# Second expert layer computed transposed, copied through SBUF and turned back on the tensor engine

A Trainium2 kernel in raw Bass, reviewed for correctness before it was run.

## The reference

~~~python
import numpy as np
import jax
import jax.numpy as jnp
def _softmax(x, axis=-1):
    return jax.nn.softmax(x, axis=axis)
def _gelu(x):
    return jax.nn.gelu(x, approximate=True)
def _silu(x):
    return jax.nn.silu(x)
def _sigmoid(x):
    return jax.nn.sigmoid(x)
def _layernorm(x, axis=-1, eps=1e-05):
    m = jnp.mean(x, axis=axis, keepdims=True)
    v = jnp.var(x, axis=axis, keepdims=True)
    return (x - m) / jnp.sqrt(v + eps)
def _scatter_add(tgt, idx, src, axis=0):
    return tgt.at[idx].add(src)
def _segment_sum(src, seg, n):
    return jax.ops.segment_sum(src, seg, n)
kernel_name = 'mk_adj_ffn_d1_adj_r2_fab8eb'
def setup_inputs(seed: int=0):
    np.random.seed(seed)
    _w = jnp.asarray
    def _rec_inputs():
        import jax
        import jax.numpy as jnp
        _gk = jax.random.key(seed)
        x = -0.001003 + 1 * jax.random.normal(jax.random.fold_in(_gk, 1), (4096, 128), jnp.float32)
        _w = (1.0 + jnp.arange(4096, dtype=jnp.float32)) ** (-0.5)
        _w = _w / _w.mean()
        _pij = jnp.clip(0.00390625 * _w[:, None] * _w[None, :], 0.0, 1.0)
        _a = jax.random.uniform(jax.random.fold_in(_gk, 2), (4096, 4096)) < _pij
        _af = _a.astype(jnp.float32)
        _af = _af * jax.random.uniform(jax.random.fold_in(_gk, 3), (4096, 4096), jnp.float32, 0.05, 0.999999)
        adj = _af
        return (x, adj)
    x, adj = _rec_inputs()
    def _L0_gnn_setup():
        import jax, jax.numpy as jnp
        import numpy as np
        N = 3072
        HID = 128
        T = 350
        DENSITY = 0.05
        key = jax.random.key(seed)
        k1, k2, k3, k4, k5, k6 = jax.random.split(key, 6)
        h = jax.random.normal(k1, (N, HID), dtype=jnp.float32)
        a = jax.random.uniform(k2, (N, N), dtype=jnp.float32)
        mask = jax.random.uniform(k3, (N, N)) < DENSITY
        adj = jnp.where(mask, a, 0.0)
        simlar = jax.random.normal(k4, (N, N), dtype=jnp.float32)
        s = 1.0 / np.sqrt(HID)
        W_proj = jax.random.uniform(k5, (HID, HID), minval=-s, maxval=s, dtype=jnp.float32)
        b_proj = jnp.zeros((HID,), dtype=jnp.float32)
        W_gcn = jax.random.uniform(k6, (HID, HID), minval=-s, maxval=s, dtype=jnp.float32)
        b_gcn = jnp.zeros((HID,), dtype=jnp.float32)
        return {'h': h, 'adj': adj, 'simlar': simlar, 'W_proj': W_proj, 'b_proj': b_proj, 'W_gcn': W_gcn, 'b_gcn': b_gcn}
    _L0_gnn_all = _L0_gnn_setup()
    _L0_gnn_in = {k: v for k, v in _L0_gnn_all.items() if k in ('W_proj', 'b_proj', 'W_gcn', 'b_gcn')}
    del _L0_gnn_all
    def _L0_ffn_setup():
        import jax, jax.numpy as jnp
        import numpy as np
        B, S, D, H, E, K = (8, 4096, 128, 512, 8, 2)
        key = jax.random.key(seed)
        ks = jax.random.split(key, 7)
        s_in = 1.0 / np.sqrt(D)
        s_hid = 1.0 / np.sqrt(H)
        return {'x': jax.random.normal(ks[0], (B, S, D), dtype=jnp.float32), 'Wg': jax.random.uniform(ks[1], (E, D), jnp.float32, -s_in, s_in), 'bg': jax.random.uniform(ks[2], (E,), jnp.float32, -s_in, s_in), 'W1': jax.random.uniform(ks[3], (E, H, D), jnp.float32, -s_in, s_in), 'b1': jax.random.uniform(ks[4], (E, H), jnp.float32, -s_in, s_in), 'W2': jax.random.uniform(ks[5], (E, D, H), jnp.float32, -s_hid, s_hid), 'b2': jax.random.uniform(ks[6], (E, D), jnp.float32, -s_hid, s_hid)}
    _L0_ffn_all = _L0_ffn_setup()
    _L0_ffn_in = {k: v for k, v in _L0_ffn_all.items() if k in ('Wg', 'bg', 'W1', 'b1', 'W2', 'b2')}
    del _L0_ffn_all
    return {'x': x, 'adj': adj, 'L0_gnn_W_proj': _L0_gnn_in['W_proj'], 'L0_gnn_b_proj': _L0_gnn_in['b_proj'], 'L0_gnn_W_gcn': _L0_gnn_in['W_gcn'], 'L0_gnn_b_gcn': _L0_gnn_in['b_gcn'], 'L0_ffn_Wg': _L0_ffn_in['Wg'], 'L0_ffn_bg': _L0_ffn_in['bg'], 'L0_ffn_W1': _L0_ffn_in['W1'], 'L0_ffn_b1': _L0_ffn_in['b1'], 'L0_ffn_W2': _L0_ffn_in['W2'], 'L0_ffn_b2': _L0_ffn_in['b2']}
def reference(x, adj, L0_gnn_W_proj, L0_gnn_b_proj, L0_gnn_W_gcn, L0_gnn_b_gcn, L0_ffn_Wg, L0_ffn_bg, L0_ffn_W1, L0_ffn_b1, L0_ffn_W2, L0_ffn_b2):
    import jax
    import jax.numpy as jnp
    def _L0_gnn_ref(h, adj, simlar, W_proj, b_proj, W_gcn, b_gcn):
        import jax, jax.numpy as jnp
        import numpy as np
        N = 3072
        HID = 128
        T = 350
        DENSITY = 0.05
        sim = jnp.tanh(adj * simlar)
        filt = sim * (adj > 0).astype(sim.dtype)
        vals, idx = jax.lax.top_k(filt, T)
        nnz = jnp.sum(filt != 0, axis=1)
        keep = jnp.arange(T)[None, :] < nnz[:, None]
        rows = jnp.arange(filt.shape[0])[:, None]
        new_adj = jnp.zeros_like(filt).at[rows, idx].set(jnp.where(keep, vals, 0.0))
        h2 = jnp.tanh(h @ W_proj + b_proj)
        feat = jax.nn.relu(new_adj @ (h2 @ W_gcn) + b_gcn)
        return feat
    def _L0_ffn_ref(x, Wg, bg, W1, b1, W2, b2):
        import jax, jax.numpy as jnp
        import numpy as np
        B, S, D, H, E, K = (8, 4096, 128, 512, 8, 2)
        gate_scores = jnp.einsum('bsd,ed->bse', x, Wg) + bg
        topk_scores, topk_idx = jax.lax.top_k(gate_scores, K)
        topk_probs = jax.nn.softmax(topk_scores, axis=-1)
        combine = jnp.sum(topk_probs[..., None] * jax.nn.one_hot(topk_idx, E, dtype=x.dtype), axis=-2)
        out = jnp.zeros_like(x)
        for e in range(E):
            h = jax.nn.relu(jnp.einsum('bsd,hd->bsh', x, W1[e]) + b1[e])
            y = jnp.einsum('bsh,dh->bsd', h, W2[e]) + b2[e]
            out = out + combine[..., e:e + 1] * y
        return out
    x = x + _L0_gnn_ref(_layernorm(x, axis=-1), adj, adj, L0_gnn_W_proj, L0_gnn_b_proj, L0_gnn_W_gcn, L0_gnn_b_gcn)
    x = x + _L0_ffn_ref(_layernorm(x, axis=-1)[None], L0_ffn_Wg, L0_ffn_bg, L0_ffn_W1, L0_ffn_b1, L0_ffn_W2, L0_ffn_b2)[0]
    return x
_drawn_inputs = setup_inputs
def setup_inputs(seed=0):
    import zlib
    import numpy as np
    out = dict(_drawn_inputs(seed))
    spreads = {'L0_gnn_b_proj': (0.0, 0.1), 'L0_gnn_b_gcn': (0.0, 0.1)}
    factors = {'L0_ffn_b1': 4.119, 'L0_ffn_b2': 3.282}
    for name, (base, spread) in spreads.items():
        noise = np.random.default_rng([zlib.crc32(name.encode()), seed]).standard_normal(out[name].shape)
        drawn = base * np.exp(spread * noise) if base else spread * noise
        out[name] = jnp.asarray(drawn.astype(out[name].dtype))
    for name, factor in factors.items():
        out[name] = (out[name] * factor).astype(out[name].dtype)
    return out
~~~

## The kernel before

This version passed the check below.

Parts that the change does not touch are left out, as marked.

~~~python
import numpy as np
import concourse.bass as bass
from concourse import mybir
from contextlib import ExitStack
P = 128
IW = 512
CK = 4
WS = 128.0
WX = 16.0
ROW = 130
TS = 256
def gnn_moe_layer(nc, x, adj_tiles, adj_rows, w_proj, b_proj, w_gcn, b_gcn,
                  w_gate, b_gate, w1, b1, w2, b2, out):
    fp32, bf16, fp16, i32 = mybir.dt.float32, mybir.dt.bfloat16, mybir.dt.float16, mybir.dt.int32
    ALU, ACT, AX = mybir.AluOpType, mybir.ActivationFunctionType, mybir.AxisListType
    N, D = x.shape
    C = N // P
    TOPK = 350
    EPS = 1e-5
    E, H = b2.shape[0], w1.shape[2]
    HB = H // P
    NB = N // IW
    NK = C // CK
    NBUF = 4
    R = 4
    SEG = P // R
    STEPS = 15
    SUB = IW // P
    PIECES = [(0, 3 * CK), (3 * CK, C)]
    XG = 4
    Q = 2 * SUB
    RS = N + TS
    NT = 2 * N // TS + E - 1
    NX = 8
    F0 = 15
    NG = (NT - F0) // NX
    AHEAD = 2
    NTA = NT + AHEAD
    PW = 512
    NPC = E * H // PW
    WAT = [1 + i for i in range(2 * NPC)]
    NCH = NB * NK
    ORDER = list(range(1, NB // 2 + 1)) + [0] + list(range(NB // 2 + 1, NB))
    START = [19, 27, 35, 43, 46, 51, 59, 66]
    AT_ADD, AT_NORM, AT_TURN, AT_COPY, AT_GATE = 1, 3, 4, 4, 6
    AT_CHOOSE, AT_SECOND, AT_EXP, AT_PLACE, AT_PROB, AT_ASSIGN = 6, 7, 7, 8, 8, 8
    OUT = 1
    FIX = NK + OUT + 2
    STEP0 = FIX + 7
    TIE = STEP0 + STEPS
    END = START[-1] + 10
    NOWHERE = 1 << 20
    xs = nc.dram_tensor("routed_rows", (E * RS + TS, ROW), fp32).ap()
    ys = nc.dram_tensor("expert_rows", (2 * N, D), fp32).ap()
    ctx = ExitStack()
    with ctx:
        ctx.enter_context(nc.allow_low_precision(reason="counts of at most 128 are exact"))
        def sb(name, shape, dt=fp32):
            return ctx.enter_context(nc.sbuf_tensor(name, shape, dt))
        def sem(name):
            return ctx.enter_context(nc.semaphore(name))
        xres = sb("xres", [P, C, D])
        g_sb = sb("g_sb", [P, C, D])
        feat_t = sb("feat_t", [P, N])
        w1h, w1l = sb("w1h", [P, E, H], fp16), sb("w1l", [P, E, H], fp16)
        w2h, w2l = sb("w2h", [P, E, HB, D], fp16), sb("w2l", [P, E, HB, D], fp16)
        wstage = sb("wstage", [P, 4, PW])
        abuf = sb("abuf", [P, NBUF, CK, IW])
        tbuf = sb("tbuf", [P, NBUF, CK, IW])
        marks = sb("marks", [P, 2, CK, IW], bf16)
        aug = sb("aug", [P, 2, 2, SUB, ROW])
        xnt = sb("xnt", [P, IW])
        t_flat = tbuf[:, :, :, :].rearrange("p a b c -> p (a b c)")
        xnorm_t = feat_t
        aug_flat = aug[:, :, :, :, :].rearrange("p a b c d -> p (a b c d)")
        h2t = aug_flat[:, 0:2 * IW].rearrange("p (a i) -> p a i", a=2)
        a_flat = abuf[:, :, :, :].rearrange("p a b c -> p (a b c)")
        xld = a_flat[:, 0:NX * 2 * ROW].rearrange("p (n s w) -> p n s w", n=NX, s=2)
        ysb = a_flat[:, 2560:2560 + NX * TS].rearrange("p (n s d) -> p n s d", n=NX, s=2)
        yin = t_flat.rearrange("p (g k c d) -> p g k c d", g=NK, k=2, d=D)
        t_half = t_flat[:, 5632:8192].bitcast(fp16)
        hh = t_half[:, 0:2 * HB * TS].rearrange("p (q h s) -> p q h s", q=2, h=HB)
        hl = t_half[:, 2 * HB * TS:4 * HB * TS].rearrange("p (q h s) -> p q h s", q=2, h=HB)
        xhl = t_half[:, 4 * HB * TS:4 * HB * TS + 4 * TS].rearrange("p (q v s) -> p q v s", q=2, v=2)
        ident = sb("ident", [P, P])
        ident_h = sb("ident_h", [P, P], fp16)
        fold = sb("fold", [P, P])
        nrm = sb("nrm", [P, SUB, D])
        xnorm = [v.rearrange("p (c d) -> p c d", d=D)
                 for v in (nrm[:, :, :].rearrange("p c d -> p (c d)"), xnt[:, :],
                           aug_flat[:, 2 * IW:3 * IW], aug_flat[:, 3 * IW:4 * IW])]
        ones_f = sb("ones_f", [P, P])
        ones_bf = sb("ones_bf", [P, P], bf16)
        before = sb("before", [P, P], bf16)
        same_row = sb("same_row", [P, P], bf16)
        before_row = sb("before_row", [P, P], bf16)
        ones_h = sb("ones_h", [P, P], fp16)
        wp_sb = sb("wp_sb", [P, D])
        wg_sb = sb("wg_sb", [P, D])
        bp_sb = sb("bp_sb", [P, 1])
        bg_sb = sb("bg_sb", [P, 1])
        gate_w = sb("gate_w", [P, E])
        gate_b = sb("gate_b", [P, E])
        b1_sb = sb("b1_sb", [P, E * HB])
        b1_f = sb("b1_f", [E * HB, P])
        b1_h = sb("b1_h", [E * HB, 2, P], fp16)
        b2_f = sb("b2_f", [2, E, D])
        b2_h = sb("b2_h", [2, E, D], fp16)
        b2_hl = sb("b2_hl", [P, E, D], fp16)
        pidx = sb("pidx", [P, 1], i32)
        is_p1 = sb("is_p1", [2, 1])
# ... lines 112 to 179 left out
        bank = [ctx.enter_context(nc.psum_tensor(f"bank{i}", [P, 512], fp32)) for i in range(8)]
        ps_feat, ps_cnt = bank[0:2], bank[2:4]
        ps_x2, ps_xn = bank[4], bank[5]
        ps_gate = bank[6][:, 0:SUB * E]
        ps_place = bank[6][:, 64:64 + Q * E].rearrange("p (q e) -> p q e", e=E)
        ps_total = bank[6][:, 64 + Q * E:64 + Q * E + E]
        ps_ncand = bank[7][:, 0:4]
        ps_tie = bank[7][:, 8:10]
        ps_flag = bank[7][:, 16:18]
        ps_rowt = bank[7][:, 128:256]
        ps_fixrow = bank[7][0:R, 256:256 + D]
        ps_fixt = bank[7][:, 384:384 + P]
        ps_xt = [bank[4 + q][:, 0:TS].bitcast(fp16) for q in range(2)]
        s_x = [sem(f"s_xpiece{i}") for i in range(len(PIECES))]
        s_w = sem("s_w")
# ... lines 195 to 263 left out
                self.score = sem("s_score" + v)
                self.df = sem("s_df" + v)
                self.ex = sem("s_ex" + v)
                self.oh = sem("s_oh" + v)
                self.meta = sem("s_meta" + v)
                self.r4 = sem("s_r4" + v)
                self.sl = sem("s_sl" + v)
                self.scat = [sem(f"s_scat{i}" + v) for i in range(2)]
        early, general = RoundSems("_early"), RoundSems("_general")
        routed, rerouted = RouteSems(""), RouteSems("_again")
        fixed_early = sem("s_fixed_early")
        s_padb = sem("s_padb")
        s_padr = sem("s_padr")
        s_tab = sem("s_tab")
        s_pads = sem("s_pads")
        s_xl = [sem(f"s_xl{i}") for i in range(NX)]
        s_xp = sem("s_xp")
        s_xc = sem("s_xc")
        s_h = sem("s_h")
        s_relu = sem("s_relu")
        s_hs = sem("s_hs")
        s_y = sem("s_y")
        s_yo = sem("s_yo")
        s_sc = [sem(f"s_sc{i}") for i in range(NX)]
        s_yl = [sem(f"s_yl{i}") for i in range(NK)]
        s_sum = sem("s_sum")
        s_out = sem("s_out")
        def fetch_rows(eng, f, r):
            eng.wait_ge(f.ids, r + 1)
            eng.sem_inc(s_spare, 1)
            for q in range(R):
                row = eng.value_load(ids[0:1, q:q + 1], min_val=0, max_val=N - 1)
                eng.dma_start(rowval[q * SEG:(q + 1) * SEG, :], adj_rows[bass.ds(row, 1), :]
                              .rearrange("o (s f) -> s (o f)", s=SEG)).then_inc(f.rows, 16)
        def load_experts(nc, eng, t, n):
            return nc.values_load_multi_w_load_instructions(
                tile_ei[0:1, bass.ds(t, n)], engines=[eng.engine], min_val=0, max_val=E - 1,
                skip_runtime_bounds_check_because="tile_ei is min(count, E - 1) of nonnegative counts")[1]
        def read_redo(eng):
            eng.wait_ge(s_redo, 1)
            eng.sem_inc(s_spare, 1)
            return eng.value_load(redo_i[0:1, 0:1], min_val=0, max_val=N)
        def read_rounds(eng):
            eng.wait_ge(s_nr, 1)
            eng.sem_inc(s_spare, 1)
            return eng.value_load(nrounds[0:1, 0:1], min_val=1, max_val=N // R)
        def norm_scale(eng, link, c0, n, fused=True):
            st, mn, vr, rs, tp = (a[:, c0:c0 + n] for a in (stats, mean, var, rstd, tmp))
            eng.tensor_tensor(mn, st[:, :, 1], st[:, :, 4], ALU.add)
# ... lines 313 to 337 left out
        def _(sp):
# ... lines 339 to 350 left out
            sp.wait_ge(s_padb, 1)
            sp.dma_start(xs[E * RS:E * RS + TS, :].rearrange("(s p) w -> p s w", p=P), pad[:, :, :]
                         ).then_inc(s_pads, 16)
            redo = read_redo(sp)
# ... lines 355 to 366 left out
            for e in range(E):
                row = sp.value_load(pad_i[0:1, e:e + 1], min_val=0, max_val=E * RS - TS)
                sp.dma_start(xs[bass.ds(row, TS), :].rearrange("(s p) w -> p s w", p=P), pad[:, :, :]
                             ).then_inc(s_pads, 16)
            sp.wait_ge(s_pads, 16 * (E + 1))
# ... lines 372 to 374 left out
            def load_tile(t, u):
                row = sp.value_load(tile_ri[0:1, bass.ds(t, 1)], min_val=0, max_val=E * RS)
                sp.dma_start(xld[:, u, :, :], xs[bass.ds(row, TS), :].rearrange("(s p) w -> p s w", p=P)
                             ).then_inc(s_xl[u], 16)
            for t in range(F0):
                if t >= NX:
                    sp.wait_ge(s_sc[t % NX], t // NX * 32)
                    sp.sem_inc(s_spare, 1)
                load_tile(t, t % NX)
            with sp.Fori(0, NG) as g:
                for j in range(NX):
                    t = F0 + j
                    sp.wait_ge(s_sc[t % NX], g * 32 + t // NX * 32)
                    sp.sem_inc(s_spare, 1)
                    load_tile(g * NX + t, t % NX)
            for t in range(NT, NTA):
                sp.wait_ge(s_sc[t % NX], t // NX * 32)
                load_tile(t, t % NX)
            for u in range(NX):
                sp.wait_ge(s_sc[u], ((NT - 1 - u) // NX + 1) * 32)
            sp.wait_ge(s_h, (NT + 1) * 2)
            sp.wait_ge(s_hs, NT * 2)
            sp.wait_ge(s_xc, NTA)
            for g in range(NK):
# ... lines 399 to 404 left out
        def _(pool):
            links = [0]
            def link(ins):
                links[0] += 1
                ins.then_inc(s_pool, 1)
                pool.wait_ge(s_pool, links[0])
            link(pool.memset(ident[:, :], 0.0))
            pool.affine_select(out=ident[:, :], in_=ident[:, :], compare_op=ALU.not_equal, fill=1.0, base=0,
                               pattern=[[-1, P]], channel_multiplier=1).then_inc(s_ident, 1)
            pool.dma_start(b1_sb[:, :], b1).then_inc(s_small, 16)
            pool.dma_start(gate_w[:, :], w_gate).then_inc(s_small, 16)
            pool.dma_start(gate_b[:, :], b_gate.rearrange("(o e) -> o e", o=1).to_broadcast([P, E])).then_inc(s_small, 16)
            for i in range(2):
                pool.dma_start(b2_f[i:i + 1, :, :], b2.rearrange("(o e) d -> o e d", o=1)).then_inc(s_small, 16)
# ... lines 419 to 433 left out
            link(pool.affine_select(out=fold[:, :], in_=fold[:, :], compare_op=ALU.not_equal, fill=0.0,
                                    base=-2 * (P - 1), pattern=[[1, P]], channel_multiplier=1))
            pool.tensor_copy(ident_h[:, :], ident[:, :]).then_inc(s_one, 1)
            link(pool.memset(ones_h[:, :], WX))
            link(pool.affine_select(out=before[:, :], in_=ones_bf[:, :], compare_op=ALU.is_ge, fill=0.0, base=-1,
# ... lines 439 to 474 left out
            link(pool.tensor_scalar(b2_hl[0:2, :, :], b2_h[:, :, :], is_p0[:, 0:1], 0.0, ALU.mult, ALU.add))
            pool.tensor_tensor(b2_hl[0:2, :, :], b2_hl[0:2, :, :], b2_f[:, :, :], ALU.add).then_inc(s_const, 1)
            def unit_column():
                pool.wait_ge(s_gp, NK)
# ... lines 479 to 496 left out
            def scale(i, b, rs):
                pool.wait_ge(rs.st, i + 1)
                norm_scale(pool, link, b * SUB, SUB, fused=False).then_inc(rs.ns, 1)
            unit_column()
            for i in range(4, 2 * NPC):
# ... lines 502 to 510 left out
            with pool.If(redo > 0):
                for b in range(NB):
                    scatter(b, rerouted)
            def store_tile(t, u, loop=True):
                pool.wait_ge(s_yo, t + 1)
                if loop:
                    pool.sem_inc(s_spare, 1)
                for s in range(2):
                    pool.indirect_dma_start(
                        ys, bass.IndirectOffsetOnAxis(ap=xld[:, u, s, D:D + 1].bitcast(i32), axis=0),
                        ysb[:, u, s, :], None, bounds_check=2 * N - 1, oob_is_err=False).then_inc(s_sc[u], 16)
            for t in range(F0):
                store_tile(t, t % NX, loop=False)
# ... lines 524 to 527 left out
        def _(dve):
# ... lines 529 to 548 left out
            CHAIN = 2 + 3 * STEPS + 1 + 4 + R
            TOTS = STEPS + 1
# ... lines 551 to 606 left out
            def first_of_max(src, m, onehot):
# ... lines 608 to 611 left out
                return dve.tensor_tensor(onehot, eidx[:, :, :], spread(pick), ALU.is_equal)
            def add_features(i, b, rs, scale=False):
                dve.wait_ge(rs.r1, i + 1)
                xb = xres[:, b * SUB:(b + 1) * SUB, :]
# ... lines 616 to 700 left out
            def split_piece(i):
                j = i % NPC
                if i < NPC:
                    hi, lo = w2h[:, j, :, :].rearrange("p b d -> p (b d)"), w2l[:, j, :, :].rearrange("p b d -> p (b d)")
                    src = wstage[:, i % 4, :]
                    dve.wait_ge(s_wst[i % 4], (i // 4 + 1) * 16)
                    dve.tensor_scalar(hi, src, WS, None, ALU.mult).then_inc(s_whi, 1)
                    dve.wait_ge(s_whi, i + 1)
                    dve.scalar_tensor_tensor(lo, src, WS, hi, ALU.mult, ALU.subtract).then_inc(s_split, 1)
                else:
                    dve.wait_ge(s_fold, j + 1)
                    dve.tensor_copy(w1h[:, j, :], bank[4 + j % 2][:, :]).then_inc(s_whi, 1)
                    dve.wait_ge(s_whi, i + 1)
                    dve.tensor_tensor(w1l[:, j, :], bank[4 + j % 2][:, :], w1h[:, j, :], ALU.subtract
                                      ).then_inc(s_split, 1)
            def split_bias():
                dve.wait_ge(s_b1t, 1)
                link(dve.tensor_scalar(b1_f[:, :], bank[7][0:E * HB, 0:P], WX, None, ALU.mult))
                dve.tensor_copy(b1_h[:, 0, :], b1_f[:, :]).then_inc(s_b1, 1)
                dve.wait_ge(s_b1, 1)
# ... lines 721 to 780 left out
            with dve.If(redo > 0):
# ... lines 782 to 805 left out
                for b in range(NB):
                    add_features(b, b, rerouted, scale=True)
                    normalise(b, b, rerouted)
                    cut_rows(b, rerouted)
# ... lines 810 to 816 left out
            link(first)
            link(dve.tensor_scalar(tiles_i[:, :], tiles[:, :], 1.0 / TS, 0.5 - 0.5 / TS, ALU.mult, ALU.add))
            link(dve.tensor_copy(tiles[:, :], tiles_i[:, :]))
            link(dve.tensor_tensor_scan(ends[:, :], ones_f[0:1, 0:E], tiles[:, :], 0.0, ALU.mult, ALU.add))
            link(dve.tensor_scalar(skip[:, :], tiles[:, :], -float(TS), float(RS), ALU.mult, ALU.add))
            TT = [1, NTA, E]
            link(dve.tensor_tensor(past, tnum[:, :, :],
                                   ends[:, :].rearrange("p (o e) -> p o e", o=1).to_broadcast(TT), ALU.is_ge))
            link(dve.tensor_reduce(tile_e[:, :], past, AX.X, ALU.add))
            link(dve.tensor_tensor(jump, past,
                                   skip[:, :].rearrange("p (o e) -> p o e", o=1).to_broadcast(TT), ALU.mult))
            link(dve.tensor_reduce(tile_r[:, :], jump, AX.X, ALU.add))
            link(dve.scalar_tensor_tensor(tile_r[:, :], tnum[:, :, 0], float(TS), tile_r[:, :], ALU.mult, ALU.add))
            dve.tensor_scalar(tile_ei[:, :], tile_e[:, :], float(E - 1), None, ALU.min)
            dve.tensor_scalar(tile_ri[:, :], tile_r[:, :], float(E * RS), None, ALU.min).then_inc(s_tab, 1)
            def copy_x(t, q, fresh=False):
                dve.wait_ge(s_xp, t + 1)
                if not fresh:
                    dve.wait_ge(s_h, (t - 1) * 2)
                dve.tensor_copy(xhl[:, q, :, :].rearrange("p v s -> p (v s)"), ps_xt[q]).then_inc(s_xc, 1)
            def cut_h(t, q):
                for half in range(2):
                    hb = slice(half * 2, half * 2 + 2)
                    dve.wait_ge(s_relu, t * 2 + half + 1)
                    dve.scalar_tensor_tensor(hl[:, q, hb, :].rearrange("p h s -> p (h s)"), bank[2 * q + half][:, :],
                                             0.0, hh[:, q, hb, :].rearrange("p h s -> p (h s)"),
                                             ALU.max, ALU.subtract).then_inc(s_hs, 1)
            copy_x(0, 0, fresh=True)
            copy_x(1, 1, fresh=True)
            for t in range(F0):
                cut_h(t, t % 2)
                copy_x(t + 2, t % 2)
            with dve.Fori(0, (NT - F0) // 2) as g:
                for j in range(2):
                    cut_h(g * 2 + F0 + j, (F0 + j) % 2)
                    copy_x(g * 2 + F0 + 2 + j, (F0 + j) % 2)
            for g in range(NK):
                xb = xres[:, g * CK:(g + 1) * CK, :]
                dve.wait_ge(s_yl[g], 32)
                link(dve.tensor_tensor(xb, xb, yin[:, g, 0, :, :], ALU.add))
                dve.tensor_tensor(xb, xb, yin[:, g, 1, :, :], ALU.add).then_inc(s_sum, 1)
        @block.scalar
        def _(act):
            act.dma_start(wp_sb[:, :], w_proj).then_inc(s_w, 16)
            act.dma_start(wg_sb[:, :], w_gcn).then_inc(s_w, 16)
            act.dma_start(bp_sb[:, :], b_proj.rearrange("(p o) -> p o", o=1)).then_inc(s_w, 16)
            act.dma_start(bg_sb[:, :], b_gcn.rearrange("(p o) -> p o", o=1)).then_inc(s_w, 16)
            act.wait_ge(s_w, 64)
            act.activation(ex[:, 0:1], bp_sb[:, 0:1], ACT.Tanh)
            def square_chunk(n):
                act.wait_ge(s_a[n % NBUF], (n // NBUF + 1) * 16)
                if n >= NBUF:
                    act.wait_ge(s_pe, n - NBUF + 1)
                act.activation(tbuf[:, n % NBUF, :, :], abuf[:, n % NBUF, :, :], ACT.Square).then_inc(s_sq, 1)
            def tanh_chunk(n):
                act.wait_ge(s_sq, n + 1)
                act.activation(tbuf[:, n % NBUF, :, :], tbuf[:, n % NBUF, :, :], ACT.Tanh).then_inc(s_t, 1)
            def turned_out(g):
                act.wait_ge(s_tr, g + 1)
                act.activation(xnorm_t[:, g * IW:(g + 1) * IW], [ps_x2, ps_xn][g % 2][:, :], ACT.Copy
                               ).then_inc(s_trc, 1)
            def projected_out(g):
                act.wait_ge(s_proj, g + 1)
                if g >= 2:
                    act.wait_ge(s_gp, g - 1)
                act.activation(h2t[:, g % 2, :], bank[6 + g % 2][:, :], ACT.Tanh, bias=bp_sb[:, 0:1]).then_inc(s_h2, 1)
            def gcn_out(g):
                act.wait_ge(s_gp, g + 1)
                act.activation(g_sb[:, g * CK:(g + 1) * CK, :],
                               ps_feat[1][:, :].rearrange("p (c d) -> p c d", c=CK), ACT.Copy).then_inc(s_g, 1)
            square_chunk(0)
            tanh_chunk(0)
# ... lines 889 to 897 left out
            def features_out(f, r):
                act.wait_ge(f.fmm, r + 1)
                act.activation(fixrow[0:R, :], ps_fixrow, ACT.Copy).then_inc(f.frow, 1)
            def relu_rows(f, r):
                act.wait_ge(f.ft, r + 1)
                act.activation(fixed[:, :], ps_fixt[:, 0:R], ACT.Relu, bias=bg_sb[:, 0:1]).then_inc(f.fix, 1)
            def copy_norm(i, rs):
                q = i % 2
                act.wait_ge(rs.r2, i + 1)
                if i:
                    act.wait_ge(rs.r3, i)
                act.activation(xnt[:, :], ps_xn[:, :], ACT.Copy).then_inc(rs.xt, 1)
                act.wait_ge(rs.cut, 2 * i + 2)
                act.activation(aug[:, q, 1, :, 0:D], aug[:, q, 0, :, 0:D], ACT.Copy).then_inc(rs.ax, 1)
            def exp_diff(i, rs):
                act.wait_ge(rs.df, i + 1)
# ... lines 914 to 939 left out
                if n == TIE + 4:
                    features_out(early, 0)
                if n == TIE + 6:
                    relu_rows(early, 0)
                for i in range(NB):
                    if n == START[i] + AT_COPY:
                        copy_norm(i, routed)
                    if n == START[i] + AT_EXP:
                        exp_diff(i, routed)
            redo = read_redo(act)
            with act.If(redo > 0):
                rounds = read_rounds(act)
                with act.Fori(0, rounds) as r:
                    tanh_rows(general, r)
                    features_out(general, r)
                    relu_rows(general, r)
                for b in range(NB):
                    copy_norm(b, rerouted)
                    exp_diff(b, rerouted)
            def relu_h(t, q, fresh=False):
                if not fresh:
                    act.wait_ge(s_y, t - 1)
                for half in range(2):
                    act.wait_ge(s_h, t * 2 + half + 1)
                    act.activation(hh[:, q, half * 2:half * 2 + 2, :].rearrange("p h s -> p (h s)"),
                                   bank[2 * q + half][:, :], ACT.Relu).then_inc(s_relu, 1)
            def y_out(t, u, q):
                act.wait_ge(s_y, t + 1)
                for s in range(2):
                    last = act.activation(ysb[:, u, s, :], bank[6 + q][:, s * D:(s + 1) * D], ACT.Copy,
                                          scale=xld[:, u, s, D + 1:D + 2])
                last.then_inc(s_yo, 1)
            for t in range(F0):
                relu_h(t, t % 2, fresh=t < 2)
                if t:
                    y_out(t - 1, (t - 1) % NX, (t - 1) % 2)
            with act.Fori(0, NG) as g:
                for j in range(NX):
                    t = F0 + j
                    relu_h(g * NX + t, t % 2)
                    y_out(g * NX + t - 1, (t - 1) % NX, (t - 1) % 2)
            y_out(NT - 1, (NT - 1) % NX, (NT - 1) % 2)
            for g in range(NK):
                act.wait_ge(s_sum, g + 1)
                act.dma_start(out[g * IW:(g + 1) * IW, :].rearrange("(c p) d -> p c d", p=P),
                              xres[:, g * CK:(g + 1) * CK, :]).then_inc(s_out, 16)
        @block.tensor
        def _(pe):
            def transposes(src, dst, done):
                for cc in range(CK):
                    last = pe.transpose(dst[:, cc * P:(cc + 1) * P], src(cc), ident[:, :])
                last.then_inc(done, 1)
            pe.wait_ge(s_ident, 1)
            pe.wait_ge(s_w, 64)
            def turn_group(g):
                pe.wait_ge(s_xn1, g + 1)
                if g >= 2:
                    pe.wait_ge(s_trc, g - 1)
                transposes(lambda cc: xnorm[g % XG][:, cc, :], [ps_x2, ps_xn][g % 2], s_tr)
            def project(g):
                pe.wait_ge(s_trc, g + 1)
                if g >= 2:
                    pe.wait_ge(s_h2, g - 1)
                pe.matmul(bank[6 + g % 2][:, :], wp_sb[:, :], xnorm_t[:, g * IW:(g + 1) * IW],
                          start=True, stop=True).then_inc(s_proj, 1)
            def gcn(g):
                pe.wait_ge(s_h2, g + 1)
                if g:
                    pe.wait_ge(s_g, g)
                for cc in range(CK):
                    last = pe.matmul(ps_feat[1][:, cc * P:(cc + 1) * P], h2t[:, g % 2, cc * P:(cc + 1) * P],
                                     wg_sb[:, :], start=True, stop=True)
                last.then_inc(s_gp, 1)
            turn_group(0)
# ... lines 1014 to 1018 left out
            TOTS = STEPS + 1
            def total_candidates(f, r, b):
                pe.wait_ge(f.part, r * TOTS + b + 1)
                pe.matmul(ps_ncand, same_row[:, :], ncand[:, :], start=True, stop=True).then_inc(f.tot, 1)
            def total_ties(f, r):
                pe.wait_ge(f.part, (r + 1) * TOTS)
                pe.matmul(ps_tie[:, 0:1], same_row[:, :], pair[:, 0:1], start=True, stop=True)
                pe.matmul(ps_tie[:, 1:2], before_row[:, :], pair[:, 1:2], start=True, stop=True
                          ).then_inc(f.tot, 1)
            def turn_rows(f, r):
                pe.wait_ge(f.keep, r + 1)
                pe.transpose(ps_rowt, rowgt[:, :], ident[:, :]).then_inc(f.rt, 1)
            def row_features(f, r, cs=range(C)):
                pe.wait_ge(f.rtc, r + 1)
# ... lines 1033 to 1036 left out
            def turn_features(f, r):
                pe.wait_ge(f.frow, r + 1)
                pe.transpose(ps_fixt, fixrow[:, :], ident[:, :]).then_inc(f.ft, 1)
            def features_back(i, b, rs):
                if i:
# ... lines 1042 to 1048 left out
            def gate(i, rs):
# ... lines 1050 to 1052 left out
                for cc in range(SUB):
                    dst = ps_gate[:, cc * E:(cc + 1) * E]
                    last = pe.matmul(dst, xnt[:, cc * P:(cc + 1) * P], gate_w[:, :], start=True, stop=True)
                last.then_inc(rs.r3, 1)
            def places(i, rs):
                pe.wait_ge(rs.oh, i + 1)
                pe.matmul(ps_place, before[:, :], oh[:, :, :], start=True, stop=False, skip_group_check=True)
                for j in range(Q - 1):
                    n = Q - 1 - j
                    pe.matmul(ps_place[:, j + 1:, :], ones_bf[:, :],
                              oh[:, j:j + 1, :].to_broadcast([P, n, E]), start=False, stop=(j == Q - 2),
                              skip_group_check=True)
                for j in range(Q):
                    last = pe.matmul(ps_total, ones_bf[:, :], oh[:, j, :], start=(j == 0), stop=(j == Q - 1))
# ... lines 1067 to 1079 left out
            def block_counts(ib):
# ... lines 1081 to 1085 left out
                for s in range(SUB):
                    last = pe.matmul(ps_cnt[ib % 2][:, s:s + 1], marks[:, ib % 2, 0, s * P:(s + 1) * P],
                                     ones_bf[:, 0:1], start=True, stop=True)
                last.then_inc(s_pc, 1)
            for n in range(END):
# ... lines 1091 to 1127 left out
                if n == NK + 1:
                    pe.wait_ge(s_small, 80)
                    pe.transpose(bank[7][0:E * HB, 0:P], b1_sb[:, :], ident[:, :]).then_inc(s_b1t, 1)
                for j in range(NPC):
                    i = NPC + j
                    if n == WAT[i] - 1:
# ... lines 1134 to 1137 left out
                        if j >= 2:
                            pe.wait_ge(s_split, i - 1)
                        pe.matmul(bank[4 + j % 2][:, :], fold[:, :], wstage[:, i % 4, :], start=True, stop=True
                                  ).then_inc(s_fold, 1)
            pe.wait_ge(s_flagged, 1)
            pe.matmul(ps_flag, ones_bf[:, :], flagged[:, :], start=True, stop=True).then_inc(s_nflags, 1)
            redo = read_redo(pe)
            with pe.If(redo > 0):
# ... lines 1146 to 1161 left out
            pe.wait_ge(s_tab, 1)
            def turn_x(t, u, q, fresh=False):
                if not fresh:
                    pe.wait_ge(s_xc, t - 1)
                for v in range(2):
                    for s in range(2):
                        last = pe.transpose(ps_xt[q][:, (v * 2 + s) * P:(v * 2 + s + 1) * P],
                                            xld[:, u, s, 0:D].bitcast(fp16)[:, v * D:(v + 1) * D], ident_h[:, :])
                last.then_inc(s_xp, 1)
            def layer1(t, q, e, fresh=False):
                pe.wait_ge(s_xc, t + 1)
                for hb in range(HB):
                    if not fresh and hb % 2 == 0:
                        pe.wait_ge(s_hs, (t - 2) * 2 + hb // 2 + 1)
                    dst = bank[2 * q + hb // 2][:, hb % 2 * TS:(hb % 2 + 1) * TS]
                    hi = w1h[:, bass.ds(e, 1), hb * P:(hb + 1) * P].rearrange("p o h -> p (o h)")
                    lo = w1l[:, bass.ds(e, 1), hb * P:(hb + 1) * P].rearrange("p o h -> p (o h)")
                    pe.matmul(dst, hi, xhl[:, q, 0, :], start=True, stop=False)
                    pe.matmul(dst, hi, xhl[:, q, 1, :], start=False, stop=False)
                    last = pe.matmul(dst, lo, xhl[:, q, 0, :], start=False, stop=True)
                    if hb % 2:
                        last.then_inc(s_h, 1)
            def layer2(t, q, e, fresh=False):
                if not fresh:
                    pe.wait_ge(s_yo, t - 1)
                for s in range(2):
                    pe.matmul(bank[6 + q][:, s * D:(s + 1) * D], ones_h[:, :],
                              b2_hl[:, bass.ds(e, 1), :].rearrange("p o d -> p (o d)"),
                              start=(s == 0), stop=False, skip_group_check=True)
                for hb in range(HB):
                    if hb % 2 == 0:
                        pe.wait_ge(s_hs, t * 2 + hb // 2 + 1)
                    hi = w2h[:, bass.ds(e, 1), hb, :].rearrange("p o d -> p (o d)")
                    lo = w2l[:, bass.ds(e, 1), hb, :].rearrange("p o d -> p (o d)")
                    for s in range(2):
                        dst = bank[6 + q][:, s * D:(s + 1) * D]
                        hs, ls = hh[:, q, hb, s * P:(s + 1) * P], hl[:, q, hb, s * P:(s + 1) * P]
                        pe.matmul(dst, hs, hi, start=False, stop=False, skip_group_check=True)
                        pe.matmul(dst, hs, lo, start=False, stop=False, skip_group_check=True)
                        last = pe.matmul(dst, ls, hi, start=False, stop=(hb == HB - 1), skip_group_check=True)
                last.then_inc(s_y, 1)
            for t in range(2):
                pe.wait_ge(s_xl[t], 16)
                turn_x(t, t, t, fresh=True)
            experts = load_experts(nc, pe, 0, NX)
            layer1(0, 0, experts[0], fresh=True)
            for t in range(F0):
                if t + 1 == NX:
                    experts = experts[NX - 1:] + load_experts(nc, pe, NX, F0 + 1 - NX)
                k = t if t + 1 < NX else t + 1 - NX
                pe.wait_ge(s_xl[(t + 2) % NX], ((t + 2) // NX + 1) * 16)
                turn_x(t + 2, (t + 2) % NX, t % 2)
                layer1(t + 1, (t + 1) % 2, experts[k + 1], fresh=t < 1)
                layer2(t, t % 2, experts[k], fresh=t < 2)
            with pe.Fori(0, NG) as g:
                experts = load_experts(nc, pe, g * NX + F0, NX + 1)
                for j in range(NX):
                    t = F0 + j
                    pe.wait_ge(s_xl[(t + 2) % NX], g * 16 + ((t + 2) // NX + 1) * 16)
                    turn_x(g * NX + t + 2, (t + 2) % NX, t % 2)
                    layer1(g * NX + t + 1, (t + 1) % 2, experts[j + 1])
                    layer2(g * NX + t, t % 2, experts[j])
def kernel(**inputs):
    import concourse.bacc as bacc
    from concourse.bass_utils import run_bass_kernel_spmd
    a = {k: np.asarray(v) for k, v in inputs.items()}
    adj = a["adj"]
    N = adj.shape[0]
    C = N // P
    w1, w2, b1 = a["L0_ffn_W1"], a["L0_ffn_W2"], a["L0_ffn_b1"]
    E, H, D = w1.shape
    laid = {
        "x": a["x"],
        "adj_tiles": adj.reshape(N // IW, IW, C // CK, CK, P).transpose(0, 2, 4, 3, 1),
        "adj_rows": adj,
        "w_proj": a["L0_gnn_W_proj"], "b_proj": a["L0_gnn_b_proj"],
        "w_gcn": a["L0_gnn_W_gcn"], "b_gcn": a["L0_gnn_b_gcn"],
        "w_gate": a["L0_ffn_Wg"].T, "b_gate": a["L0_ffn_bg"],
        "w1": w1.transpose(2, 0, 1),
        "b1": b1.reshape(E * (H // P), P).T,
        "w2": w2.reshape(E, D, H // P, P).transpose(3, 0, 2, 1),
        "b2": a["L0_ffn_b2"],
    }
    nc = bacc.Bacc("TRN2", target_bir_lowering=False, num_devices=1)
    arrays, args = {}, []
    for name, v in laid.items():
        v = np.ascontiguousarray(v)
        arrays["in_" + name] = v
        args.append(nc.dram_tensor("in_" + name, v.shape, mybir.dt.from_np(v.dtype), kind="ExternalInput").ap())
    res = nc.dram_tensor("out_0", a["x"].shape, mybir.dt.float32, kind="ExternalOutput").ap()
# ... lines 1252 to 1255 left out
~~~

## The change

The second layer of each routed expert tile now keeps the `w2` slices as the stationary operand and streams all 256 tokens of a tile, so each product term of a weight slice is one 256-column matmul instead of two of 128. The result arrives as features by tokens in the lower half of `bank[6 + q]`. The vector engine copies it to `yt`, the tensor engine transposes it into the upper half of the same bank, and the scalar engine scales it into `ysb`. Two new semaphores, `s_yt` and `s_ytc`, carry the extra hand-offs, and the turn and the scaled copy run one and two tiles behind so that the engines overlap.

~~~diff
--- before.py
+++ after.py
@@ -75,8 +75,9 @@
         aug_flat = aug[:, :, :, :, :].rearrange("p a b c d -> p (a b c d)")
         h2t = aug_flat[:, 0:2 * IW].rearrange("p (a i) -> p a i", a=2)
         a_flat = abuf[:, :, :, :].rearrange("p a b c -> p (a b c)")
         xld = a_flat[:, 0:NX * 2 * ROW].rearrange("p (n s w) -> p n s w", n=NX, s=2)
+        yt = a_flat[:, 5120:5120 + 2 * TS].rearrange("p (q s) -> p q s", q=2)
         ysb = a_flat[:, 2560:2560 + NX * TS].rearrange("p (n s d) -> p n s d", n=NX, s=2)
         yin = t_flat.rearrange("p (g k c d) -> p g k c d", g=NK, k=2, d=D)
         t_half = t_flat[:, 5632:8192].bitcast(fp16)
         hh = t_half[:, 0:2 * HB * TS].rearrange("p (q h s) -> p q h s", q=2, h=HB)
@@ -281,8 +282,10 @@
         s_xc = sem("s_xc")
         s_h = sem("s_h")
         s_relu = sem("s_relu")
         s_hs = sem("s_hs")
+        s_yt = sem("s_yt")
+        s_ytc = sem("s_ytc")
         s_y = sem("s_y")
         s_yo = sem("s_yo")
         s_sc = [sem(f"s_sc{i}") for i in range(NX)]
         s_yl = [sem(f"s_yl{i}") for i in range(NK)]
@@ -840,17 +843,26 @@
                     dve.wait_ge(s_relu, t * 2 + half + 1)
                     dve.scalar_tensor_tensor(hl[:, q, hb, :].rearrange("p h s -> p (h s)"), bank[2 * q + half][:, :],
                                              0.0, hh[:, q, hb, :].rearrange("p h s -> p (h s)"),
                                              ALU.max, ALU.subtract).then_inc(s_hs, 1)
+            def yt_out(t, q, fresh=False):
+                dve.wait_ge(s_yt, t + 1)
+                if not fresh:
+                    dve.wait_ge(s_y, t - 1)
+                dve.tensor_copy(yt[:, q, :], bank[6 + q][:, 0:TS]).then_inc(s_ytc, 1)
             copy_x(0, 0, fresh=True)
             copy_x(1, 1, fresh=True)
             for t in range(F0):
                 cut_h(t, t % 2)
+                if t:
+                    yt_out(t - 1, (t - 1) % 2, fresh=t < 3)
                 copy_x(t + 2, t % 2)
             with dve.Fori(0, (NT - F0) // 2) as g:
                 for j in range(2):
                     cut_h(g * 2 + F0 + j, (F0 + j) % 2)
+                    yt_out(g * 2 + F0 + j - 1, (F0 + j - 1) % 2)
                     copy_x(g * 2 + F0 + 2 + j, (F0 + j) % 2)
+            yt_out(NT - 1, (NT - 1) % 2)
             for g in range(NK):
                 xb = xres[:, g * CK:(g + 1) * CK, :]
                 dve.wait_ge(s_yl[g], 32)
                 link(dve.tensor_tensor(xb, xb, yin[:, g, 0, :, :], ALU.add))
@@ -957,29 +969,30 @@
                     copy_norm(b, rerouted)
                     exp_diff(b, rerouted)
             def relu_h(t, q, fresh=False):
                 if not fresh:
-                    act.wait_ge(s_y, t - 1)
+                    act.wait_ge(s_yt, t - 1)
                 for half in range(2):
                     act.wait_ge(s_h, t * 2 + half + 1)
                     act.activation(hh[:, q, half * 2:half * 2 + 2, :].rearrange("p h s -> p (h s)"),
                                    bank[2 * q + half][:, :], ACT.Relu).then_inc(s_relu, 1)
             def y_out(t, u, q):
                 act.wait_ge(s_y, t + 1)
                 for s in range(2):
-                    last = act.activation(ysb[:, u, s, :], bank[6 + q][:, s * D:(s + 1) * D], ACT.Copy,
+                    last = act.activation(ysb[:, u, s, :], bank[6 + q][:, TS + s * D:TS + (s + 1) * D], ACT.Copy,
                                           scale=xld[:, u, s, D + 1:D + 2])
                 last.then_inc(s_yo, 1)
             for t in range(F0):
                 relu_h(t, t % 2, fresh=t < 2)
-                if t:
-                    y_out(t - 1, (t - 1) % NX, (t - 1) % 2)
+                if t > 1:
+                    y_out(t - 2, (t - 2) % NX, (t - 2) % 2)
             with act.Fori(0, NG) as g:
                 for j in range(NX):
                     t = F0 + j
                     relu_h(g * NX + t, t % 2)
-                    y_out(g * NX + t - 1, (t - 1) % NX, (t - 1) % 2)
-            y_out(NT - 1, (NT - 1) % NX, (NT - 1) % 2)
+                    y_out(g * NX + t - 2, (t - 2) % NX, (t - 2) % 2)
+            for t in range(NT - 2, NT):
+                y_out(t, t % NX, t % 2)
             for g in range(NK):
                 act.wait_ge(s_sum, g + 1)
                 act.dma_start(out[g * IW:(g + 1) * IW, :].rearrange("(c p) d -> p c d", p=P),
                               xres[:, g * CK:(g + 1) * CK, :]).then_inc(s_out, 16)
@@ -1182,24 +1195,28 @@
                     if hb % 2:
                         last.then_inc(s_h, 1)
             def layer2(t, q, e, fresh=False):
                 if not fresh:
-                    pe.wait_ge(s_yo, t - 1)
-                for s in range(2):
-                    pe.matmul(bank[6 + q][:, s * D:(s + 1) * D], ones_h[:, :],
-                              b2_hl[:, bass.ds(e, 1), :].rearrange("p o d -> p (o d)"),
-                              start=(s == 0), stop=False, skip_group_check=True)
+                    pe.wait_ge(s_ytc, t - 1)
+                dst = bank[6 + q][:, 0:TS]
+                pe.matmul(dst, b2_hl[:, bass.ds(e, 1), :].rearrange("p o d -> p (o d)"),
+                          ones_h[:, :].rearrange("p (o s) -> p o s", o=1).to_broadcast([P, 2, P]),
+                          start=True, stop=False)
                 for hb in range(HB):
                     if hb % 2 == 0:
                         pe.wait_ge(s_hs, t * 2 + hb // 2 + 1)
                     hi = w2h[:, bass.ds(e, 1), hb, :].rearrange("p o d -> p (o d)")
                     lo = w2l[:, bass.ds(e, 1), hb, :].rearrange("p o d -> p (o d)")
-                    for s in range(2):
-                        dst = bank[6 + q][:, s * D:(s + 1) * D]
-                        hs, ls = hh[:, q, hb, s * P:(s + 1) * P], hl[:, q, hb, s * P:(s + 1) * P]
-                        pe.matmul(dst, hs, hi, start=False, stop=False, skip_group_check=True)
-                        pe.matmul(dst, hs, lo, start=False, stop=False, skip_group_check=True)
-                        last = pe.matmul(dst, ls, hi, start=False, stop=(hb == HB - 1), skip_group_check=True)
+                    pe.matmul(dst, hi, hh[:, q, hb, :], start=False, stop=False)
+                    pe.matmul(dst, hi, hl[:, q, hb, :], start=False, stop=False)
+                    last = pe.matmul(dst, lo, hh[:, q, hb, :], start=False, stop=(hb == HB - 1))
+                last.then_inc(s_yt, 1)
+            def turn_y(t, q, fresh=False):
+                pe.wait_ge(s_ytc, t + 1)
+                if not fresh:
+                    pe.wait_ge(s_yo, t - 1)
+                for s in range(2):
+                    last = pe.transpose(bank[6 + q][:, TS + s * D:TS + (s + 1) * D], yt[:, q, s * P:(s + 1) * P], ident[:, :])
                 last.then_inc(s_y, 1)
             for t in range(2):
                 pe.wait_ge(s_xl[t], 16)
                 turn_x(t, t, t, fresh=True)
@@ -1211,17 +1228,21 @@
                 k = t if t + 1 < NX else t + 1 - NX
                 pe.wait_ge(s_xl[(t + 2) % NX], ((t + 2) // NX + 1) * 16)
                 turn_x(t + 2, (t + 2) % NX, t % 2)
                 layer1(t + 1, (t + 1) % 2, experts[k + 1], fresh=t < 1)
+                if t:
+                    turn_y(t - 1, (t - 1) % 2, fresh=t < 3)
                 layer2(t, t % 2, experts[k], fresh=t < 2)
             with pe.Fori(0, NG) as g:
                 experts = load_experts(nc, pe, g * NX + F0, NX + 1)
                 for j in range(NX):
                     t = F0 + j
                     pe.wait_ge(s_xl[(t + 2) % NX], g * 16 + ((t + 2) // NX + 1) * 16)
                     turn_x(g * NX + t + 2, (t + 2) % NX, t % 2)
                     layer1(g * NX + t + 1, (t + 1) % 2, experts[j + 1])
+                    turn_y(g * NX + t - 1, (t - 1) % 2)
                     layer2(g * NX + t, t % 2, experts[j])
+            turn_y(NT - 1, (NT - 1) % 2)
 def kernel(**inputs):
     import concourse.bacc as bacc
     from concourse.bass_utils import run_bass_kernel_spmd
     a = {k: np.asarray(v) for k, v in inputs.items()}
~~~

## The check

The check is the build for the chip, then a run in the instruction-level simulator with its race detector on. The run must end, and the outputs must be finite and agree with the reference within bounds. The ways it can end:

A. it passes
B. a data race: two accesses to the same memory (SBUF, PSUM or DRAM) that nothing orders, a PSUM bank conflict among them
C. a semaphore race: a wait that different increments can meet, or an increment or clear that is not ordered with a wait and can change what the wait sees
D. deadlock or hang: instructions wait on each other for ever, whether the build finds the cycle, the simulator stops, or the run times out
E. NaN or inf turns up in an output or on the way
F. wrong values: finite, but they differ from the reference by more than the check allows
G. a read of memory that was never written or still holds another tile's data, or an access out of bounds
H. the build refuses the kernel: no space, an operand or instruction that the hardware rules do not allow, or a check of the builder such as low-precision accumulation
I. the chip stops the program with an error

## The review, before the run

Constants: NT = 39, F0 = 15, NG = 3, NX = 8, TS = 256. At step t, PE runs `turn_x(t+2)`, `layer1(t+1)`, `turn_y(t-1)`, `layer2(t)`. DVE runs `cut_h(t)`, `yt_out(t-1)`, `copy_x(t+2)`. ACT runs `relu_h(t)`, `y_out(t-2)`.

**Banks 6 and 7, the riskiest place.** Each bank now has two halves with separate hand-offs.
- Lower half: `layer2(t)` writes it after `pe.wait_ge(s_ytc, t - 1)`, so `yt_out(t-2)` has read it.
- Upper half: `turn_y(t)` writes it after `pe.wait_ge(s_yo, t - 1)`, so `y_out(t-2)` has read it.

By bytes both are right. By bank they are not, because `y_out(t-2)` reads columns 256 to 511 of `bank[6 + t%2]` and `layer2(t)` writes columns 0 to 255 of that same bank.

The last `s_yo` wait before `layer2(t)` is in `turn_y(t-1)`, for t-2, which covers only `y_out(t-3)`. The path through `s_ytc` reaches `relu_h(t)`, which precedes `y_out(t-2)` on ACT. The path through `s_xl` and `s_sc` reaches only `y_out(t-6)`.

The first case is t = 2. `layer2(2)` opens bank 6 with `start=True` while `y_out(0)` may still be reading it, and `turn_y(1)` is fresh and waits for no `s_yo`. The old `pe.wait_ge(s_yo, t - 1)` in `layer2` ordered exactly this pair.

The Trainium skill ("PSUM — Partial Sum Buffer") says two engines on one bank and quadrant collide even at disjoint columns, and asks for guarding by bank. PE usually reaches `layer2(t)` well after `y_out(t-2)`, but that is timing, not order. A detector that goes by ordering at bank level reports it.

**Other PSUM hand-offs.** `yt_out(t)` against `turn_y(t)` is ordered by `s_ytc`. `yt_out(t)` against `y_out(t-2)` is ordered through `cut_h(t+1)` and `relu_h(t+1)`. Layer 1 still waits `s_hs` per whole bank. No transpose lands in a bank while its accumulation group is open, so `start=True` cannot clear a partial sum.

**`yt`.** Columns 5120 to 5631 of `a_flat` are clear of `xld` (to 2080) and `ysb` (2560 to 4608). Earlier uses of `abuf` finish before the tile loads that lead here. Overwriting is guarded by `dve.wait_ge(s_y, t - 1)`, so `turn_y(t-2)` has finished. Safe among the aliases shown.

**`hh`, `hl`.** `relu_h(t)` now waits `s_yt >= t-1`, so `layer2(t-2)` is done. `cut_h` follows through `s_relu`. Safe.

**`xld`, `ysb`, tail.** A full `s_sc` implies `s_yo`, `s_y`, `s_ytc` and `s_yt` for every tile, so `yin` cannot overwrite operands in use.

**Counts.**
- `yt_out`: 0 to 13, then 14 to 37, then 38.
- `turn_y`: the same ranges.
- `y_out`: 0 to 12, then 13 to 36, then 37 and 38.

Each gives 39 increments, and slots and parities match, since the loops advance by NX = 8 tiles, or by 2 on DVE.

**Deadlock.** `turn_y(t-1)` needs `yt_out(t-1)`, which needs `cut_h(t)`, `relu_h(t)` and `layer1(t)`, all from PE step t-1 or earlier. At the tail, `turn_y(38)` needs `s_ytc` 39 and `s_yo` 37, both reachable. No cycle.

**Shapes and numerics.** `hi` as stationary and `hh` as moving give features by tokens. The three product terms are the old ones, and the bias is still `b2_hl` times 16. Turning back puts tokens on partitions, which matches the scale `xld[:, u, s, D + 1:D + 2]`. The bias matmul pairs a two-dimensional `dst` with a [P, 2, P] moving operand. Both hold 256 elements per partition, so a refusal is a small risk.

Least trust: `layer2`'s single wait on `s_ytc`, with nothing that orders it after `y_out(t-2)` on the same bank. What remains open is whether the detector judges PSUM by bank or by bytes.

A 0.27, B 0.60, C 0.01, D 0.02, E 0.01, F 0.03, G 0.01, H 0.04, I 0.01

Forecast: B.

## The result

The version failed with a data race.

~~~text
PsumBankConflict: PSUM bank conflict (core 0): PE WRITE(bank6) and the earlier Activation READ(bank6) both use PSUM bank 6, partitions 0-31, and nothing orders them: the earlier instruction is Activation instruction #205 and engine PE is only synchronized with Activation instructions through #203. Two engines may not access one 2048-byte PSUM bank within the same 32-partition quadrant at the same time, reads included and whether or not their bytes overlap (here partitions 0-127 on Activation and 0-127 on PE): the bank is one single-ported RAM per partition and the hardware does not arbitrate. On trn2 the NEFF runs to completion and NRT reports TRAINIUM_NC_ERROR_TYPE_PSUM_COLLISION (NRT_EXEC_COMPLETED_WITH_ERR, code 1004), a colliding read can return corrupted data and a colliding Activation or DVE write is mostly dropped; measured for every pairing of a PE write, an Activation read or write and a DVE read or write in one block, clean across quadrants and across banks. Order the two with a semaphore wait, or put them on different banks. (neuron-cc's scheduler fences such pairs, in a pass concourse does not run; Tile serializes the accesses to each PSUM bank.)
Prior Instruction I-5366 : ACT Activation out=[dt.float32@abuf_set+2688:[[8192, 128], [1, 128]]] in=[dt.float32@bank6_set+384:[[512, 128], [1, 128]], 0, dt.float32@abuf_set+259:[[8192, 128], [1, 1]], 0] func=ActivationFunctionType.Copy  update:S[s_yo]++1
Current Instruction I-7230 :  PE Matmult out=[dt.float32@bank6_set:[[512, 128], [1, 256]]] in=[dt.float16@ones_h_set:[[128, 128], [0, 2], [1, 128]], dt.float16@b2_hl_set:R[PE_tmp_7228][[1024, 128], [1, 128]]] start_tensor_calc=True stop_tensor_calc=False tile_size=(128, 128) tile_position=(0, 0) 
~~~

## The repair

A later version passed the same check. Against the failing version:

~~~diff
--- before.py
+++ after.py
@@ -838,29 +838,27 @@
                     dve.wait_ge(s_h, (t - 1) * 2)
                 dve.tensor_copy(xhl[:, q, :, :].rearrange("p v s -> p (v s)"), ps_xt[q]).then_inc(s_xc, 1)
             def cut_h(t, q):
                 for half in range(2):
                     hb = slice(half * 2, half * 2 + 2)
                     dve.wait_ge(s_relu, t * 2 + half + 1)
                     dve.scalar_tensor_tensor(hl[:, q, hb, :].rearrange("p h s -> p (h s)"), bank[2 * q + half][:, :],
                                              0.0, hh[:, q, hb, :].rearrange("p h s -> p (h s)"),
                                              ALU.max, ALU.subtract).then_inc(s_hs, 1)
-            def yt_out(t, q, fresh=False):
+            def yt_out(t, q):
                 dve.wait_ge(s_yt, t + 1)
-                if not fresh:
-                    dve.wait_ge(s_y, t - 1)
                 dve.tensor_copy(yt[:, q, :], bank[6 + q][:, 0:TS]).then_inc(s_ytc, 1)
             copy_x(0, 0, fresh=True)
             copy_x(1, 1, fresh=True)
             for t in range(F0):
                 cut_h(t, t % 2)
                 if t:
-                    yt_out(t - 1, (t - 1) % 2, fresh=t < 3)
+                    yt_out(t - 1, (t - 1) % 2)
                 copy_x(t + 2, t % 2)
             with dve.Fori(0, (NT - F0) // 2) as g:
                 for j in range(2):
                     cut_h(g * 2 + F0 + j, (F0 + j) % 2)
                     yt_out(g * 2 + F0 + j - 1, (F0 + j - 1) % 2)
                     copy_x(g * 2 + F0 + 2 + j, (F0 + j) % 2)
             yt_out(NT - 1, (NT - 1) % 2)
             for g in range(NK):
                 xb = xres[:, g * CK:(g + 1) * CK, :]
@@ -1190,53 +1188,51 @@
                     hi = w1h[:, bass.ds(e, 1), hb * P:(hb + 1) * P].rearrange("p o h -> p (o h)")
                     lo = w1l[:, bass.ds(e, 1), hb * P:(hb + 1) * P].rearrange("p o h -> p (o h)")
                     pe.matmul(dst, hi, xhl[:, q, 0, :], start=True, stop=False)
                     pe.matmul(dst, hi, xhl[:, q, 1, :], start=False, stop=False)
                     last = pe.matmul(dst, lo, xhl[:, q, 0, :], start=False, stop=True)
                     if hb % 2:
                         last.then_inc(s_h, 1)
             def layer2(t, q, e, fresh=False):
                 if not fresh:
-                    pe.wait_ge(s_ytc, t - 1)
+                    pe.wait_ge(s_yo, t - 1)
                 dst = bank[6 + q][:, 0:TS]
                 pe.matmul(dst, b2_hl[:, bass.ds(e, 1), :].rearrange("p o d -> p (o d)"),
                           ones_h[:, :].rearrange("p (o s) -> p o s", o=1).to_broadcast([P, 2, P]),
                           start=True, stop=False)
                 for hb in range(HB):
                     if hb % 2 == 0:
                         pe.wait_ge(s_hs, t * 2 + hb // 2 + 1)
                     hi = w2h[:, bass.ds(e, 1), hb, :].rearrange("p o d -> p (o d)")
                     lo = w2l[:, bass.ds(e, 1), hb, :].rearrange("p o d -> p (o d)")
                     pe.matmul(dst, hi, hh[:, q, hb, :], start=False, stop=False)
                     pe.matmul(dst, hi, hl[:, q, hb, :], start=False, stop=False)
                     last = pe.matmul(dst, lo, hh[:, q, hb, :], start=False, stop=(hb == HB - 1))
                 last.then_inc(s_yt, 1)
-            def turn_y(t, q, fresh=False):
+            def turn_y(t, q):
                 pe.wait_ge(s_ytc, t + 1)
-                if not fresh:
-                    pe.wait_ge(s_yo, t - 1)
                 for s in range(2):
                     last = pe.transpose(bank[6 + q][:, TS + s * D:TS + (s + 1) * D], yt[:, q, s * P:(s + 1) * P], ident[:, :])
                 last.then_inc(s_y, 1)
             for t in range(2):
                 pe.wait_ge(s_xl[t], 16)
                 turn_x(t, t, t, fresh=True)
             experts = load_experts(nc, pe, 0, NX)
             layer1(0, 0, experts[0], fresh=True)
             for t in range(F0):
                 if t + 1 == NX:
                     experts = experts[NX - 1:] + load_experts(nc, pe, NX, F0 + 1 - NX)
                 k = t if t + 1 < NX else t + 1 - NX
                 pe.wait_ge(s_xl[(t + 2) % NX], ((t + 2) // NX + 1) * 16)
                 turn_x(t + 2, (t + 2) % NX, t % 2)
                 layer1(t + 1, (t + 1) % 2, experts[k + 1], fresh=t < 1)
                 if t:
-                    turn_y(t - 1, (t - 1) % 2, fresh=t < 3)
+                    turn_y(t - 1, (t - 1) % 2)
                 layer2(t, t % 2, experts[k], fresh=t < 2)
             with pe.Fori(0, NG) as g:
                 experts = load_experts(nc, pe, g * NX + F0, NX + 1)
                 for j in range(NX):
                     t = F0 + j
                     pe.wait_ge(s_xl[(t + 2) % NX], g * 16 + ((t + 2) // NX + 1) * 16)
                     turn_x(g * NX + t + 2, (t + 2) % NX, t % 2)
                     layer1(g * NX + t + 1, (t + 1) % 2, experts[j + 1])
                     turn_y(g * NX + t - 1, (t - 1) % 2)
~~~

## Which parts matter

Each of these was run through the same check:

- only the part of the repair at lines 857 to 857 (from `yt_out(t - 1, (t - 1) % 2, fresh=t < 3)`) of the failing version: was refused by the build ("ValueError: I-4516: sem-ge-imm wait on semaphore #236 (s_y) compares with -1, which the hardware reads as unsigned 4294967295. A wait value must be between 0 and 2147483647. /   line 1274, in kernel: r = run_bass_kernel_spmd(nc, [arrays], core_ids=[0])")
- only the part of the repair at lines 1199 to 1199 (from `pe.wait_ge(s_ytc, t - 1)`) of the failing version: passed the check
- only the part of the repair at lines 1233 to 1233 (from `turn_y(t - 1, (t - 1) % 2, fresh=t < 3)`) of the failing version: was refused by the build ("ValueError: I-7129: sem-ge-imm wait on semaphore #237 (s_yo) compares with -1, which the hardware reads as unsigned 4294967295. A wait value must be between 0 and 2147483647. /   line 1274, in kernel: r = run_bass_kernel_spmd(nc, [arrays], core_ids=[0])")

## Why

**The lines.** `bank[6 + q]` now serves two hand-offs. `layer2` writes columns 0 to 255, and `turn_y` writes columns 256 to 511, which `y_out` reads on ACT. The change also replaced the wait at the head of `layer2` with `pe.wait_ge(s_ytc, t - 1)`. That wait says `yt_out(t-2)` has read the lower half. It says nothing of `y_out(t-2)`, which reads the upper half of the same bank.

**The order of events.** At step t, ACT runs `relu_h(t)` and then `y_out(t-2)`. PE runs `turn_x(t+2)`, `layer1(t+1)`, `turn_y(t-1)`, `layer2(t)`. PE's knowledge of ACT when it reaches `layer2(t)` comes chiefly from three places (the `s_xc` and `s_hs` waits in `layer1(t+1)` reach no further than `relu_h(t-1)`):
- `turn_y(t-1)` waits `s_yo` for t-2, which covers `y_out` up to tile t-3.
- `turn_y(t-1)` also waits `s_ytc` for t, so `yt_out(t-1)` is done. On DVE that follows `cut_h(t)`, which waited for both halves of `relu_h(t)`.
- The `s_xl` wait reaches only `y_out(t-6)`, through `s_sc`.

So PE is ordered after `relu_h(t)` and not after the two reads that come next on ACT. The message agrees. Its read is #205 and PE is synchronized through #203. This fits the second half of `relu_h` as #203, with the two `y_out` reads as #204 and #205.

The operands fit too. Output 2688 is 2560 + 128, input 384 is TS + 128, and scale 259 is 130 + 129. Together they mean slot u = 0, s = 1, so the tile is a multiple of 8. The message does not say which one. The first such case is tile 0, read beside `layer2(2)`. The PE instruction is the bias matmul that opens the group.

**The repair.** Line 1199, `pe.wait_ge(s_yo, t - 1)` in `layer2`, passed on its own, so it is the cure. `s_yo` is raised by the last read of `y_out`, so value t-1 means `y_out(t-2)` has finished.

The new wait also keeps what the old one gave. `y_out(t-2)` waited `s_y` for `turn_y(t-2)`, which waited `s_ytc` for `yt_out(t-2)`. This is real ordering, not a silenced check. It makes no cycle, because `y_out(t-2)` needs only PE work up to step t-1.

**The other lines.** The dropped waits are redundant after the repair:
- In `turn_y(t)`, `layer2(t)` has already waited the same `s_yo` value.
- In `yt_out(t)`, `s_yt` implies `layer2(t)`, which comes after `turn_y(t-2)` on PE.

The run of line 1199 alone still had these waits, so removing them is a clean-up. The two refused parts tell nothing of the race. Each removed `fresh` at the call while the definition still waited `t - 1`, which is -1 for tile 0.

**A second unordered pair.** Both `yt_out(38)` on DVE and `y_out(36)` on ACT read bank 6. The order between them for earlier tiles runs through `cut_h(t+1)`, and there is no `cut_h(39)`. Line 1199 orders this pair too, through `layer2(38)` and `s_yt`. That the failing version would have been stopped there is not run, since the check reported the PE write first.

The runs do not show what the stricter wait costs in time.

## On a chip

It can do harm on a chip when the two accesses coincide: the Trainium skill's page "PSUM — Partial Sum Buffer" and the tool message both say that a PE write beside a read on ACT in one bank and quadrant raises a collision error (1004) even at disjoint columns, and that the read can return wrong data. The code forbids no overlap between `y_out(t-2)` and `layer2(t)`, but no run shown tells whether they meet in time.

## The review in hindsight

The review was right in cause and letter. The deciding step was to leave the bytes and ask the question again by bank: "By bytes both are right. By bank they are not". It then listed the main paths from ACT to PE before `layer2(t)` and found that the nearest ends at `relu_h(t)`, which fits the #203 of the message. It also noted that the old `s_yo` wait had ordered this pair, and that line is the repair.

One safe line was wrong at the edge: "`yt_out(t)` against `y_out(t-2)` is ordered through `cut_h(t+1)` and `relu_h(t+1)`." The argument was taken to hold for all t. The loops end with `cut_h(38)`, so the call `yt_out(NT - 1, (NT - 1) % 2)` after the loop has no such cover, and tile 38 was unordered as well.

The doubt left open, whether the detector judges by bank or by bytes, is settled by the message: "whether or not their bytes overlap".

## What to carry to other kernels

When a PSUM bank is split into halves with separate hand-offs, order every pair of engines on the whole bank, as the Trainium skill's PSUM page asks, not on the columns each one touches. When a wait is swapped for a wait on another semaphore, list all the accesses the old one ordered and find what orders each of them now. Prove the order by semaphore paths, and repeat the proof for the calls that stand after the loop, where the neighbouring trip that carried it may be missing.
